# A change to a kernel

A Trainium2 kernel in raw Bass. Each change is traced through the code before it is run; then its result is given, and at the end why.

## The inputs

From the reference program:

~~~python
kernel_name = 'mk_gnn_preln_d4_gnn_r64_a3c9f1'
~~~

The reference program's inputs, by name, type and shape:

~~~text
x: float32 [100000, 16]
src: int32 [50000]
dst: int32 [50000]
edge_attr_2: float32 [50000, 2]
edge_type_8: int32 [50000]
edge_weight: float32 [50000]
L0_gnn_weight: float32 [4, 4, 16, 16]
L1_gnn_pre_w1: float32 [16, 256]
L1_gnn_pre_b1: float32 [256]
L1_gnn_pre_w2: float32 [256, 256]
L1_gnn_pre_b2: float32 [256]
L1_gnn_conv_w: float32 [256, 256]
L1_gnn_conv_b: float32 [256]
L1_gnn_post_w1: float32 [512, 256]
L1_gnn_post_b1: float32 [256]
L1_gnn_post_w2: float32 [256, 16]
L1_gnn_post_b2: float32 [16]
L2_gnn_W1: float32 [8, 16, 32]
L2_gnn_root1: float32 [16, 32]
L2_gnn_b1: float32 [32]
L2_gnn_W2: float32 [8, 32, 16]
L2_gnn_root2: float32 [32, 16]
L2_gnn_b2: float32 [16]
~~~

## The kernel

This version passes the check below. Parts that the changes do not touch are left out, as marked.

~~~python
from contextlib import ExitStack
import concourse.bass as bass
from concourse import mybir
P = 128
NODES, EDGES, F, F2, HID, RELS, BASIS, STEPS = 100000, 50000, 16, 32, 256, 8, 4, 4
NODE_PARTS = 125
NODE_COLS = NODES // NODE_PARTS
COLS = 392
SLOTS = COLS * P
GROUP, RING = 8, 7
BODY = GROUP * RING
TURNS = COLS // BODY
FULL_PARTS = EDGES // COLS
REST = EDGES - FULL_PARTS * COLS
REC = 8
LO_BITS = 9
LO, HI = 1 << LO_BITS, 256
PAD_KEY = 196 << LO_BITS
# ... lines 19 to 24 left out
fp32, fp16, bf16, i32 = mybir.dt.float32, mybir.dt.float16, mybir.dt.bfloat16, mybir.dt.int32
# ... lines 26 to 28 left out
class Chain:
    def __init__(self, eng, sem, turn=None, per_turn=0, before=0):
        self.eng, self.sem, self.n = eng, sem, before
        self.turn, self.per_turn = turn, per_turn
    def do(self, ins):
        ins.then_inc(self.sem, 1)
        self.n += 1
        return self
    def sync(self):
        base = 0 if self.turn is None else self.turn * self.per_turn
        self.eng.wait_ge(self.sem, base + self.n)
class Phase:
    spent = []
    MOST = 32
    def __init__(self, nc, name):
        self.nc, self.name, self.ctx, self.own = nc, name, ExitStack(), []
# ... lines 45 to 51 left out
    def sb(self, name, shape, dt=fp32):
        return self.ctx.enter_context(self.nc.sbuf_tensor(f"{self.name}_{name}", shape, dt))
    def ps(self, name, shape, dt=fp32):
        return self.ctx.enter_context(self.nc.psum_tensor(f"{self.name}_{name}", shape, dt))
    def sem(self, name):
        sem = self.ctx.enter_context(self.nc.semaphore(f"{self.name}_{name}"))
        self.own.append(sem.num)
        return sem
    def block(self):
        return self.ctx.enter_context(self.nc.Block())
# ... lines 62 to 66 left out
        def _(sp):
            first = 0
            for n in range(1, len(nums) + 1):
                if n == len(nums) or nums[n] != nums[n - 1] + 1:
                    sp.sem_clear(range(nums[first], nums[n - 1] + 1))
                    first = n
class PoolRing:
    def __init__(self, ctx, nc, name="all"):
        self.sems = [ctx.enter_context(nc.semaphore(f"pool_dma_{name}{g}")) for g in range(RING)]
        self.before = [0] * RING
    def done(self, eng, slot, count):
        eng.wait_ge(self.sems[slot], self.before[slot] + count)
    def end_phase(self, slots, count):
        for g in slots:
            self.before[g] += count
def node_rows(dram):
    return dram.rearrange("(p j) f -> p (j f)", p=NODE_PARTS)
def node_dma(eng, out, in_, sem):
    eng.dma_start(out[0:112], in_[0:112]).then_inc(sem, 16)
    eng.dma_start(out[112:NODE_PARTS], in_[112:NODE_PARTS]).then_inc(sem, 16)
def turns(eng, body, count=TURNS):
# ... lines 88 to 90 left out
class NormSteps:
    def __init__(self, ph, nc, s, piece, add_table, out_table):
        N = NODE_PARTS
        self.nc, self.s, self.piece = nc, s, piece
        self.src = add_table
        self.dst = node_rows(out_table)
# ... lines 97 to 102 left out
        self.landed, self.used, self.own, self.centred, self.squared, self.varied, self.rooted, self.done, self.stored, self.tick = (
            ph.sem("norm_" + n) for n in ("landed", "used", "own", "centred", "squared", "varied", "rooted", "done", "stored", "tick"))
# ... lines 105 to 108 left out
    def store(self, sp, i):
        w = self.piece * F
        sp.wait_ge(self.done, i + 1)
        node_dma(sp, self.dst[:, bass.ds(i * w, w)], self.h[:], self.stored)
    def dve(self, dve, i):
# ... lines 114 to 127 left out
        def total():
# ... lines 129 to 131 left out
            dve.sem_inc(self.tick, 1)
            nc.vector.tensor_reduce(self.mean[:], by_node(x), AX, ALU.add).then_inc(self.own, 1)
        def centre():
            dve.wait_ge(self.own, OWN * i + 2)
            wait(dve, self.done, i)
# ... lines 137 to 146 left out
        def finish():
            dve.wait_ge(self.own, OWN * i + 7)
            wait(dve, self.stored, 32 * i)
            nc.vector.scalar_tensor_tensor(out=by_node(self.h[:]), in0=by_node(self.cent[:]), scalar=0.0,
                                           in1=spread(self.inv[:]), op0=ALU.max, op1=ALU.mult).then_inc(self.done, 1)
# ... lines 152 to 161 left out
        nc = self.nc
        def square():
            act.wait_ge(self.centred, i + 1)
            wait(act, self.varied, i)
            nc.scalar.activation(self.square[:], self.cent[:], ACT.Square).then_inc(self.squared, 1)
        def root():
            act.wait_ge(self.varied, i + 1)
            nc.scalar.activation(self.root[:], self.var[:], ACT.Sqrt).then_inc(self.rooted, 1)
        return [square, root]
def wait(eng, sem, value):
    if not isinstance(value, int) or value > 0:
        eng.wait_ge(sem, value)
def setup_phase(nc, d, s):
    with Phase(nc, "su") as ph:
        keys = {n: ph.sb(n, [P, COLS], i32) for n in ("src", "dst", "typ")}
        wts = ph.sb("wts", [P, COLS])
        attr = ph.sb("attr", [P, COLS, 2])
# ... lines 179 to 193 stand in the diff
            nc.gpsimd.affine_select(out=tri[:], in_=tri[:], compare_op=ALU.is_gt, fill=0.0,
# ... lines 195 to 263 stand in the diff
            c.do(nc.vector.tensor_reduce(any_fall[:], falls[:], AX, ALU.max))
            c.sync()
            nc.vector.tensor_copy(any16[:], any_fall[:]).then_inc(found, 1)
            dve.wait_ge(counted, 1)
            c.do(nc.vector.tensor_copy(flag[:], total_ps[0:1, 0:1]))
            c.sync()
        @block.tensor
        def _(pe):
            pe.wait_ge(found, 1)
            nc.tensor.matmul(total_ps[:, 0:1], s["ones16"][:], any16[:], start=True, stop=True).then_inc(counted, 1)
def histogram_phase(nc, s, name, rec, scratch):
    with Phase(nc, name) as ph:
        ki = ph.sb("ki", [P, COLS], i32)
        digit = {"lo": ph.sb("lo", [P, COLS], i32), "hi": ph.sb("hi", [P, COLS], i32)}
        part = {n: ph.sb(n, [P, COLS], i32) for n in ("lo_a", "lo_b", "hi_a", "hi_b")}
        width = {"lo_a": 16, "lo_b": 32, "hi_a": 16, "hi_b": 16}
        hot = {n: ph.sb(n + "_hot", [P, BODY, w], fp16) for n, w in width.items()}
        zero16 = ph.sb("zero16", [P, 32], fp16)
        count_ps = {n: ph.ps(n + "_count", [16, 512]) for n in ("lo", "hi")}
        count = {"lo": ph.sb("count_lo", [16, 32]), "hi": ph.sb("count_hi", [16, 16])}
        flat = {"lo": ph.sb("flat_lo", [P, LO]), "hi": ph.sb("flat_hi", [P, HI])}
        start = ph.sb("start", [P, LO])
        start_i = ph.sb("start_i", [P, LO], i32)
        each_i = ph.sb("each_i", [P, LO], i32)
        over_i = ph.sb("over_i", [P, LO], i32)
        hot_built, hot_used, counted, flattened = ph.sem("hot_built"), ph.sem("hot_used"), ph.sem("counted"), ph.sem("flattened")
        own, taken, peown = ph.sem("own"), ph.sem("taken"), ph.sem("peown")
        split = {"lo": 32, "hi": 16}
        block = ph.block()
        @block.vector
        def _(dve):
            c = Chain(dve, own)
            c.do(nc.vector.tensor_copy(ki[:], rec[:, :, 0]))
            c.do(nc.vector.memset(zero16[:], 0.0))
            c.sync()
            c.do(nc.vector.tensor_scalar(digit["lo"][:], ki[:], LO - 1, None, ALU.bitwise_and))
# ... lines 300 to 303 left out
            c.do(nc.vector.tensor_scalar(part["lo_a"][:], digit["lo"][:], 5, None, ALU.logical_shift_right))
            c.do(nc.vector.tensor_scalar(part["lo_b"][:], digit["lo"][:], 31, None, ALU.bitwise_and))
            c.do(nc.vector.tensor_scalar(part["hi_a"][:], digit["hi"][:], 4, None, ALU.logical_shift_right))
            c.do(nc.vector.tensor_scalar(part["hi_b"][:], digit["hi"][:], 15, None, ALU.bitwise_and))
# ... lines 308 to 317 left out
            dve.wait_ge(counted, 1)
# ... lines 319 to 334 left out
        def _(pe):
# ... lines 336 to 351 left out
            last.then_inc(counted, 1)
        @block.sync
        def _(sp):
            sp.wait_ge(taken, 2)
            sp.dma_start(scratch["lo"].rearrange("(a b) -> a b", a=16), count["lo"][:]).then_inc(peown, 16)
            sp.dma_start(scratch["hi"].rearrange("(a b) -> a b", a=16), count["hi"][:]).then_inc(peown, 16)
            sp.wait_ge(peown, 32)
            sp.dma_start(flat["lo"][:], scratch["lo"].partition_broadcast(P)).then_inc(flattened, 16)
            sp.dma_start(flat["hi"][:], scratch["hi"].partition_broadcast(P)).then_inc(flattened, 16)
            sp.wait_ge(flattened, 32)
def zero_tables(sp, s, zeroed):
    n = 0
    for table in s["zero_tables"]:
        rows = node_rows(table)
        piece = 3200 if rows.shape[1] % 3200 == 0 else 3400
        for a in range(0, rows.shape[1], piece):
            node_dma(sp, rows[:, a:a + piece], s["zero"][0:NODE_PARTS, 0:piece], zeroed)
            n += 32
    for row in s["zero_rows"]:
# ... lines 371 to 376 stand in the diff
        hot = ph.sb("hot", [P, NO, buckets], fp16)
        away = ph.sb("away", [P, 2, buckets], fp16)
        seen = ph.sb("seen", [P, NO, buckets], fp16)
        junk = ph.sb("junk", [P, NJ, buckets])
        digit = ph.sb("digit", [P, COLS // SHARE])
        rank = ph.sb("rank", [P, RING, GROUP])
        rank_i = ph.sb("rank_i", [P, GROUP], i32)
        row_i = ph.sb("row_i", [P, GROUP], i32)
        col_i = ph.sb("col_i", [P, GROUP], i32)
        place = ph.sb("place", [P, RING, GROUP], i32)
        data = ph.sb("data", [P, RING, GROUP * REC])
        sums = ph.ps("sums", [P, NO, 512])
        hot_by_act, hot_by_dve, seen_added = ph.sem("hot_by_act"), ph.sem("hot_by_dve"), ph.sem("seen_added")
        summed, rank_read = ph.sem("summed"), ph.sem("rank_read")
        away_ok, made = ph.sem("away_ok"), ph.sem("made")
        placed, staged, turn_sem, own = ph.sem("placed"), ph.sem("staged"), ph.sem("turn"), ph.sem("own")
        ring = s["ring"]
# ... lines 394 to 398 left out
        block = ph.block()
        def wait_hot(eng, t, k):
            if k % SHARE == SHARE - 1:
                eng.wait_ge(hot_by_dve, t * (BODY // SHARE) + k // SHARE + 1)
            else:
                eng.wait_ge(hot_by_act, t * (BODY // SHARE * (SHARE - 1)) + k // SHARE * (SHARE - 1) + k % SHARE + 1)
        @block.vector
        def _(dve):
# ... lines 407 to 446 left out
            def index_steps(c, t, g, j, first_turn):
                def whole():
                    if not first_turn:
                        ring.done(dve, g, 16 * GROUP * t)
                    dve.wait_ge(rank_read, t * BODY + j + 1)
                    if first:
                        c.do(nc.vector.tensor_copy(rank_i[:], rank[:, g, :]))
                    else:
                        nc.vector.tensor_copy(place[:, g, :], rank[:, g, :]).then_inc(placed, 1)
# ... lines 456 to 466 left out
        def _(pe):
            def sum_columns(t, first_turn):
                for k in range(BODY):
# ... lines 470 to 474 left out
                    dst = sums[:, b, 0:buckets]
                    nc.tensor.matmul(dst, s["ones16"][:], seen[:, b, :], start=True, stop=False)
                    nc.tensor.matmul(dst, s["earlier16"][:], hot[:, b, :], start=False, stop=True).then_inc(summed, 1)
            turns(pe, sum_columns)
        @block.scalar
        def _(act):
# ... lines 481 to 484 left out
            def columns(t, first_turn):
# ... lines 486 to 494 left out
                for n, k in enumerate(mine):
# ... lines 496 to 498 left out
                    if k % GROUP == 0:
                        if not first_turn:
                            ring.done(act, g, 16 * GROUP * t)
                        nc.scalar.copy(data[:, g, :].rearrange("p (k w) -> p k w", w=REC),
                                       rec[:, bass.ds(t * BODY + g * GROUP, GROUP), :]).then_inc(staged, 1)
# ... lines 504 to 513 left out
            def _(sp):
                aside(sp)
        if norm:
            @block.sync
            def _(sp):
                norm.store(sp, 0)
                turns(sp, lambda t, first: norm.store(sp, t + 1))
                sp.wait_ge(norm.stored, 32 * (TURNS + 1))
        @block.gpsimd
        def _(pool):
            def move(t, first_turn):
                for g in range(RING):
                    pool.wait_ge(placed, RING * t + g + 1)
                    pool.sem_inc(turn_sem, 1)
                    pool.wait_ge(staged, RING * t + g + 1)
                    pool.sem_inc(turn_sem, 1)
                    for k in range(GROUP):
                        pool.indirect_dma_start(
                            out=out, out_offset=bass.IndirectOffsetOnAxis(ap=place[:, g, k:k + 1], axis=0),
                            in_=data[:, g, k * REC:(k + 1) * REC], in_offset=None).then_inc(ring.sems[g], 16)
# ... lines 534 to 537 left out
def reload_phase(nc, s, name, rec, table):
    with Phase(nc, name) as ph:
        loaded, own = ph.sem("loaded"), ph.sem("own")
        ki = ph.sb("ki", [P, COLS], i32)
        block = ph.block()
        @block.sync
        def _(sp):
            sp.dma_start(rec[:], table.rearrange("(p j) w -> p j w", j=COLS)).then_inc(loaded, 16)
        @block.vector
        def _(dve):
            dve.wait_ge(loaded, 16)
            c = Chain(dve, own)
            c.do(nc.vector.tensor_copy(ki[:], rec[:, :, 0]))
            c.sync()
            c.do(nc.vector.tensor_scalar(ki[:], ki[:], LO_BITS, None, ALU.logical_shift_right))
            c.sync()
            c.do(nc.vector.tensor_scalar(s["minus_hi"][:], ki[:], -1.0, None, ALU.mult))
            c.sync()
def enter_phase(nc):
    with Phase(nc, "enter") as ph:
        entered = ph.sem("entered")
        block = ph.block()
        @block.sync
        def _(sp):
            sp.sem_inc(entered, 1)
        @block.gpsimd
        def _(pool):
            pool.wait_ge(entered, 1)
        @block.scalar
        def _(act):
            act.wait_ge(entered, 1)
        @block.vector
        def _(dve):
            dve.wait_ge(entered, 1)
        @block.tensor
        def _(pe):
            pe.wait_ge(entered, 1)
def sort_records(nc, s, n, rec, scratch, halfway, out, aside=None, normed=None):
# ... lines 576 to 579 left out
def order_phase(nc, s, name, table, o, payload):
    with Phase(nc, name) as ph:
        rec = ph.sb("rec", [P, COLS, REC])
        before, after = ph.sb("before", [P, REC]), ph.sb("after", [P, REC])
        key = o["key"]
# ... lines 585 to 587 left out
        cleared, loaded, own, flags, turned = (ph.sem(n) for n in ("cleared", "loaded", "own", "flags", "turned"))
        block = ph.block()
        rows = table.rearrange("(p j) w -> p j w", j=COLS)
        @block.sync
        def _(sp):
            sp.dma_start(rec[:], rows).then_inc(loaded, 16)
            sp.wait_ge(cleared, 2)
            sp.dma_start(before[1:P, :], rows[0:P - 1, COLS - 1, :]).then_inc(loaded, 16)
            sp.dma_start(after[0:P - 1, :], rows[1:P, 0, :]).then_inc(loaded, 16)
        @block.vector
        def _(dve):
            nc.vector.memset(before[:], -1.0).then_inc(cleared, 1)
            nc.vector.memset(after[:], -1.0).then_inc(cleared, 1)
            dve.wait_ge(loaded, 48)
# ... lines 602 to 605 left out
            c.do(nc.vector.tensor_copy(o["other"][:], rec[:, :, 1]))
# ... lines 607 to 621 left out
            dve.sem_inc(flags, 1)
# ... lines 623 to 627 left out
        def _(pe):
            pe.wait_ge(flags, 1)
            nc.tensor.transpose(flag_ps[:, 0, :], flag[:, 0, :], s["ident"][:])
            nc.tensor.transpose(flag_ps[:, 1, :], flag[:, 1, :], s["ident"][:]).then_inc(turned, 1)
# ... lines 632 to 636 left out
        before = 0.0 if first else msgs[:, bass.ds(t * BODY - 1, 1), f]
# ... lines 638 to 640 left out
def message_phase(nc, s, name, table, fin, o, wpad, weights, fout, msgs):
# ... lines 642 to 647 left out
    with Phase(nc, name) as ph:
        idx = ph.sb("idx", [P, RING, GROUP], i32)
        rows = ph.sb("rows", [P, RING, GROUP * fin])
# ... lines 651 to 655 left out
        bank_full, scaled, summed, tick = ph.sem("bank_full"), ph.sem("scaled"), ph.sem("summed"), ph.sem("tick")
        scanned, gather = ph.sem("scanned"), o["gather"]
        ring = s["ring"]
        block = ph.block()
        @block.gpsimd
        def _(pool):
            def fetch(t, first):
                for g in range(RING):
                    pool.wait_ge(staged, RING * t + g + 1)
                    pool.sem_inc(tick, 1)
                    if not first:
                        pool.wait_ge(turned, RING * (t - 1) + g + 1)
                        pool.sem_inc(tick, 1)
                    for k in range(GROUP):
                        pool.indirect_dma_start(
                            out=rows[:, g, k * fin:(k + 1) * fin], out_offset=None, in_=table,
                            in_offset=bass.IndirectOffsetOnAxis(ap=idx[:, g, k:k + 1], axis=0)).then_inc(ring.sems[g], 16)
# ... lines 673 to 694 left out
                        last = nc.tensor.transpose(rows_ps[:, n * P:(n + 1) * P], rows[:, g, n * P:(n + 1) * P], s["ident"][:])
# ... lines 696 to 728 left out
def carry_phase(nc, s, name, o, msgs, width):
    with Phase(nc, name) as ph:
# ... lines 731 to 735 left out
        own, scanned, turned, chained, back = (ph.sem(n) for n in ("own", "scanned", "turned", "chained", "back"))
        block = ph.block()
        w = width
        @block.vector
        def _(dve):
# ... lines 741 to 745 left out
            dve.sem_inc(scanned, 1)
# ... lines 747 to 751 left out
            dve.sem_inc(chained, 1)
# ... lines 753 to 760 left out
        def _(pe):
            pe.wait_ge(scanned, 1)
            nc.tensor.transpose(last_ps[0:w, 0:P], msgs[:, COLS - 1, 0:w], s["ident"][:]).then_inc(turned, 1)
            pe.wait_ge(chained, 1)
            nc.tensor.transpose(carry_ps[:, 0:w], carry_t[0:w, :], s["ident"][0:w, 0:w]).then_inc(back, 1)
def write_phase(nc, s, name, o, msgs, width, table, beside=None):
    with Phase(nc, name) as ph:
        idx = ph.sb("idx", [P, RING, GROUP], i32)
        data = ph.sb("data", [P, RING, GROUP * width])
        staged, tick = ph.sem("staged"), ph.sem("tick")
        ring = s["ring"]
        block = ph.block()
# ... lines 773 to 775 left out
        def _(act):
            def stage(t, first):
                for g in range(RING):
                    if not first:
                        ring.done(act, g, 16 * GROUP * t)
                    col = bass.ds(t * BODY + g * GROUP, GROUP)
                    nc.scalar.copy(idx[:, g, :], o["write"][:, col]).then_inc(staged, 1)
                    nc.scalar.copy(data[:, g, :].rearrange("p (k w) -> p k w", w=width), msgs[:, col, :]).then_inc(staged, 1)
            turns(act, stage)
        @block.gpsimd
        def _(pool):
            def put(t, first):
                for g in range(RING):
                    pool.wait_ge(staged, 2 * (RING * t + g + 1))
                    pool.sem_inc(tick, 1)
                    for k in range(GROUP):
                        pool.indirect_dma_start(
                            out=table, out_offset=bass.IndirectOffsetOnAxis(ap=idx[:, g, k:k + 1], axis=0),
                            in_=data[:, g, k * width:(k + 1) * width], in_offset=None,
                            bounds_check=NODES - 1, oob_is_err=False).then_inc(ring.sems[g], 16)
# ... lines 796 to 799 left out
def norm_phase(nc, s, name, add_table, out_table):
# ... lines 801 to 803 left out
    N = NODE_PARTS
    with Phase(nc, name) as ph:
# ... lines 806 to 811 left out
        own, centred, squared, varied, rooted, done = (ph.sem(n) for n in ("own", "centred", "squared", "varied", "rooted", "done"))
        landed = [ph.sem(f"landed{b}") for b in range(2)]
        stored = [ph.sem(f"stored{b}") for b in range(2)]
        used = ph.sem("used")
        block = ph.block()
        src = None if add_table is None else node_rows(add_table)
        dst = node_rows(out_table)
# ... lines 819 to 821 left out
        def _(sp):
            for i in range(NP):
                if src is not None:
                    if i >= 2:
                        sp.wait_ge(used, i - 1)
                    node_dma(sp, add[:, i % 2, :], src[:, i * PIECE * wa:(i + 1) * PIECE * wa], landed[i % 2])
        @block.vector
        def _(dve):
# ... lines 830 to 845 left out
            def scale(i):
# ... lines 847 to 861 left out
                if i >= 2:
                    dve.wait_ge(stored[i % 2], 32 * (i // 2))
# ... lines 864 to 866 left out
                nc.vector.scalar_tensor_tensor(out=res[:, :, 0:F], in0=by_node(cent[:, i % 2, :]), scalar=0.0,
                                               in1=spread(inv[:]), op0=ALU.max, op1=ALU.mult).then_inc(done, 1)
                dve.wait_ge(done, i + 1)
# ... lines 870 to 875 left out
        def _(act):
# ... lines 877 to 880 left out
            for i in range(NP):
# ... lines 882 to 885 left out
                act.wait_ge(done, i + 1)
                node_dma(act, dst[:, i * PIECE * wh:(i + 1) * PIECE * wh], h[:, i % 2, :], stored[i % 2])
            for b in range(2):
                act.wait_ge(stored[b], 32 * ((NP + 1 - b) // 2))
def basis_phase(nc, s, attr, basis, place):
    B = BASIS
    with Phase(nc, "hat") as ph:
# ... lines 893 to 897 left out
        own, set_, far, near = ph.sem("own"), ph.sem("set"), ph.sem("far"), ph.sem("near")
        block = ph.block()
        @block.vector
        def _(dve):
            dve.wait_ge(numbered, 1)
            nc.vector.tensor_copy(place, place_i[:])
            for u in range(B):
                nc.vector.memset(shift[:, u:u + 1], 1.0 - u * 2.0 / (B - 1)).then_inc(set_, 1)
            dve.wait_ge(near, 1)
            nc.vector.tensor_tensor(basis[:].rearrange("p e (u v) -> p e u v", v=B),
                                    hat[:, 0, :, :].unsqueeze(3).to_broadcast([P, COLS, B, B]),
                                    hat[:, 1, :, :].unsqueeze(2).to_broadcast([P, COLS, B, B]), ALU.mult).then_inc(own, 1)
            dve.wait_ge(own, 1)
        @block.gpsimd
        def _(pool):
            nc.gpsimd.iota(place_i[:], pattern=[[1, COLS]], base=1, channel_multiplier=COLS).then_inc(numbered, 1)
        @block.scalar
        def _(act):
            act.wait_ge(set_, B)
            for a in range(2):
                for u in range(B):
                    nc.scalar.activation(away[:, a, :, u], attr[:, :, a], ACT.Abs, bias=shift[:, u:u + 1]).then_inc(far, 1)
            act.wait_ge(far, 2 * B)
            nc.scalar.activation(hat[:], away[:], ACT.Relu, bias=s["ones"][:, 0:1], scale=-(B - 1) / 2.0).then_inc(near, 1)
def pad_phase(nc, name, tiles, places):
    with Phase(nc, name) as ph:
        zeroed, loaded = ph.sem("zeroed"), ph.sem("loaded")
        block = ph.block()
        @block.vector
        def _(dve):
            for tile in tiles:
                nc.vector.memset(tile, 0.0).then_inc(zeroed, 1)
        @block.sync
        def _(sp):
            sp.wait_ge(zeroed, len(tiles))
            for place, source in places:
                sp.dma_start(place, source).then_inc(loaded, 16)
            if places:
                sp.wait_ge(loaded, 16 * len(places))
def split_steps(nc, x, stack):
    part = lambda a, n: stack[:, :, a * F:(a + n) * F].rearrange("p c (n f) -> p c n f", f=F)
# ... lines 939 to 944 left out
class Split:
    def __init__(self, eng, own, done):
        self.eng, self.own, self.done = eng, own, done
    def start(self, steps, count):
        self.steps, self.count, self.n = steps, count, 0
    def step(self):
        last = len(self.steps) - 1
        wait(self.eng, self.own, last * self.count + self.n)
        ins = self.steps[self.n]()
        ins.then_inc(self.own if self.n < last else self.done, 1)
# ... lines 955 to 958 left out
def split_phase(nc, name, rows, width, loads, out, copies, ones=None):
    with Phase(nc, name) as ph:
        full = ph.sb("full", [rows, width])
        parts = ph.sb("parts", [rows, 3, width], bf16)
        loaded, own, split, laid = (ph.sem(n) for n in ("loaded", "own", "split", "laid"))
        block = ph.block()
        @block.sync
        def _(sp):
            for columns, source in loads:
                sp.dma_start(full[:, columns], source).then_inc(loaded, 16)
            sp.wait_ge(split, 1)
            for n in range(copies):
                sp.dma_start(out[rows * n:rows * (n + 1), :], parts[:, n % 3, :]).then_inc(laid, 16)
            sp.wait_ge(laid, 16 * copies)
        @block.vector
        def _(dve):
            if ones is not None:
                nc.vector.memset(ones, 1.0)
            dve.wait_ge(loaded, 16 * len(loads))
# ... lines 978 to 984 left out
            dve.sem_inc(split, 1)
def fold_phase(nc, s, d, w):
    H2 = HID // P
    with Phase(nc, "fold") as ph:
# ... lines 989 to 996 left out
        loaded, turned, copied, made, own = (ph.sem(n) for n in ("loaded", "turned", "copied", "made", "own"))
        block = ph.block()
# ... lines 999 to 1003 left out
        def _(sp):
            for tile, m in mats:
                sp.dma_start(tile, m.rearrange("(h p) o -> p h o", p=P)).then_inc(loaded, 16)
            for tile, v in vecs:
                for h in range(H2):
                    sp.dma_start(tile[:, h:h + 1], v[h * P:(h + 1) * P].rearrange("(p a) -> p a", a=1)).then_inc(loaded, 16)
            sp.wait_ge(loaded, 16 * (4 + 4 * H2))
# ... lines 1011 to 1015 left out
                    last = nc.tensor.transpose(turn_ps[:, k, i * P:(i + 1) * P], pre[:, i, k * P:(k + 1) * P], s["ident"][:])
# ... lines 1017 to 1031 left out
        def _(dve):
            dve.wait_ge(turned, 1)
            nc.vector.tensor_copy(pre_t[:], turn_ps[:]).then_inc(copied, 1)
            dve.wait_ge(made, 1)
            for m, n in enumerate(("msg", "self")):
                nc.vector.tensor_copy(w[n][:], prod_ps[n][:])
                nc.vector.tensor_tensor(w[n + "_b"][:], bias_ps[:, m * H2:(m + 1) * H2], bias[n][:], ALU.add)
def node_mlp_phase(nc, s, w, add_table, table, out, tiles, idx, edge_rows):
# ... lines 1040 to 1043 left out
    with Phase(nc, "nmlp") as ph:
        norm = NormSteps(ph, nc, s, R5 * NCHUNK, add_table, table)
        rows = norm.h[:].rearrange("p (k w) -> p k w", k=R5)
# ... lines 1047 to 1056 left out
        back, back_ok, tick = ph.sem("back"), ph.sem("back_ok"), ph.sem("tick")
        split, own = ph.sem("split"), ph.sem("own")
        idx_staged = ph.sem("idx_staged")
        ring = s["ring"]
        block = ph.block()
        dst = node_rows(out)
# ... lines 1063 to 1068 left out
        def _(sp):
            norm.load(sp, 0)
            norm.load(sp, 1)
            norm.store(sp, 0)
            def move(t):
                norm.load(sp, t + 1)
                norm.store(sp, t)
            with sp.Fori(1, NT - 1) as t:
                move(t)
            norm.store(sp, NT - 1)
            sp.wait_ge(norm.stored, 32 * NT)
# ... lines 1080 to 1122 left out
                    last = nc.tensor.transpose(back_ps[0:N, g * P:(g + 1) * P], res[:, g * N:(g + 1) * N], s["ident"][:])
# ... lines 1124 to 1262 left out
        made, out, landed, turned, own = (ph.sem(n) for n in ("made", "out", "landed", "turned", "own"))
        block = ph.block()
# ... lines 1265 to 1267 left out
            c.do(nc.vector.tensor_scalar(clamped[:], o["key"][:], float(NODES - 1), None, ALU.min))
# ... lines 1269 to 1277 left out
        def _(sp):
            sp.wait_ge(made, 1)
            for a, src in enumerate((o["other"], clamped, o["write"])):
                sp.dma_start(flats[a].rearrange("(p j) -> p j", j=COLS), src[:]).then_inc(out, 16)
            sp.dma_start(same_flat.rearrange("(p j) -> p j", j=COLS), same16[:]).then_inc(out, 16)
            sp.wait_ge(out, 64)
            for a in range(3):
                sp.dma_start(back[:, a, :, :], flats[a].rearrange("(b q p) -> q b p", q=Q, p=P)).then_inc(landed, 16)
            sp.wait_ge(landed, 48)
        @block.tensor
        def _(pe):
            pe.wait_ge(landed, 48)
            for a in range(3):
                for b in range(B):
                    last = nc.tensor.transpose(turned_ps[:, a, b * Q:(b + 1) * Q], back[:, a, b, :], s["ident"][0:Q, 0:Q])
            last.then_inc(turned, 1)
def edge_mlp_phase(nc, s, w, table, tiles, same_flat, out, idx, rows):
# ... lines 1295 to 1323 left out
    with Phase(nc, "emlp") as ph:
# ... lines 1325 to 1335 left out
        staged, tick, turned, rows_ok = ph.sem("staged"), ph.sem("tick"), ph.sem("turned"), ph.sem("rows_ok")
# ... lines 1337 to 1339 left out
        own = {n: ph.sem("own_" + n) for n in "mz"}
        ring = s["ring"]
        same_in = ph.sem("same_in")
        block = ph.block()
        side = {"m": 0, "z": 1}
        @block.sync
        def _(sp):
            def load(t, first):
                for b in range(2):
                    c = 2 * t + b
                    wait(sp, scanned, PIECES * c)
                    sp.dma_start(same[:], same_flat[bass.ds(c * E, E)].partition_broadcast(P)).then_inc(same_in, 16)
            turns(sp, load)
        @block.gpsimd
        def _(pool):
            def put(c, b):
                pool.wait_ge(back_ok, c + 1)
                pool.sem_inc(tick, 1)
                for k in range(CHUNK):
                    pool.indirect_dma_start(
                        out=out, out_offset=bass.IndirectOffsetOnAxis(ap=idx_out[:, b, k:k + 1], axis=0),
                        in_=res_rows[:, b, k * F:(k + 1) * F], in_offset=None,
                        bounds_check=NODES - 1, oob_is_err=False).then_inc(ring.sems[4 + b], 16)
            def fetch(kind, c, b):
                e = side[kind]
                pool.wait_ge(staged, c + 1)
                pool.sem_inc(tick, 1)
                if not isinstance(c, int) or c >= 2:
                    pool.wait_ge(split[kind], c - 1)
                    pool.sem_inc(tick, 1)
                for k in range(CHUNK):
                    pool.indirect_dma_start(
                        out=rows[:, b, e, k * F:(k + 1) * F], out_offset=None, in_=table,
                        in_offset=bass.IndirectOffsetOnAxis(ap=idx[:, b, e, k:k + 1], axis=0)).then_inc(ring.sems[2 * b + e], 16)
# ... lines 1374 to 1506 left out
        def _(dve):
# ... lines 1508 to 1587 left out
            dve.sem_inc(staged, 1)
# ... lines 1589 to 1598 left out
def count_beside(nc, s, o, kind, inverse, ph, block):
    R = RELS
    hot = ph.sb("hot", [P, COLS, R])
    seen = ph.sb("seen", [P, COLS, R])
    after = ph.sb("after", [P, COLS])
# ... lines 1604 to 1608 left out
    own, ready, turned, chained, back = (ph.sem("count_" + n) for n in ("own", "ready", "turned", "chained", "back"))
    @block.vector
    def _(dve):
# ... lines 1612 to 1616 left out
        c.do(nc.vector.tensor_scalar(in_last[:], o["key"][:], o["key"][:, COLS - 1:COLS], None, ALU.is_equal))
# ... lines 1618 to 1624 left out
        dve.sem_inc(ready, 1)
# ... lines 1626 to 1630 left out
        dve.sem_inc(chained, 1)
# ... lines 1632 to 1644 left out
        dve.sem_inc(ready, 1)
# ... lines 1646 to 1650 left out
        dve.sem_inc(chained, 1)
# ... lines 1652 to 1665 left out
    def _(pe):
        for n in range(2):
            pe.wait_ge(ready, n + 1)
            col = COLS - 1 if n == 0 else 0
            nc.tensor.transpose(edge_ps[:, 0:P], seen[:, col, :], s["ident"][:]).then_inc(turned, 1)
            pe.wait_ge(chained, n + 1)
            nc.tensor.transpose(carry_ps[:, 0:R], carry_t[:], s["ident"][0:R, 0:R]).then_inc(back, 1)
# ... lines 1673 to 1676 left out
        block = ph.block()
        @block.vector
        def _(dve):
            nc.vector.tensor_tensor(hot[:], s["iota"][:, 0:RELS].unsqueeze(1).to_broadcast([P, COLS, RELS]),
                                    kind[:].unsqueeze(2).to_broadcast([P, COLS, RELS]), ALU.is_equal).then_inc(hot_built, 1)
            dve.wait_ge(hot_built, 1)
            nc.vector.tensor_tensor(weights[:], hot[:], inverse[:].unsqueeze(2).to_broadcast([P, COLS, RELS]), ALU.mult)
def node_relation_phase(nc, s, w, table, agg, mid_table):
# ... lines 1685 to 1687 left out
    with Phase(nc, "nrel") as ph:
        rows = ph.sb("rows", [N, R5, W1])
# ... lines 1690 to 1698 left out
        mid_turned, mid_t_ok, out_made, out_ok, tick = (ph.sem(n) for n in ("mid_turned", "mid_t_ok", "out_made", "out_ok", "tick"))
        landed = [ph.sem(f"landed{k}") for k in range(R5)]
        ring = s["ring"]
        block = ph.block()
        src, agg_rows, dst = node_rows(table), node_rows(agg), node_rows(mid_table)
# ... lines 1704 to 1715 left out
        def _(sp):
            def load(t, first):
                for k in range(R5):
                    wait(sp, mid_sum, R5 * (t - 1) + k + 1)
                    node_dma(sp, rows[:, k, :], src[:, bass.ds((t * R5 + k) * W1, W1)], landed[k])
                    node_dma(sp, sums[:, k, :], agg_rows[:, bass.ds((t * R5 + k) * W2, W2)], landed[k])
            turns(sp, load, NT)
# ... lines 1723 to 1816 left out
        def _(pool):
            def store(t, first):
                for k in range(R5):
                    pool.wait_ge(mid_ok, R5 * t + k + 1)
                    pool.sem_inc(tick, 1)
                    pool.dma_start(dst[:, bass.ds((t * R5 + k) * W2, W2)], mid[:, k, :]).then_inc(ring.sems[k], 16)
            turns(pool, store, NT)
            for k in range(R5):
                ring.done(pool, k, 16 * NT)
    s["ring"].end_phase(range(5), 16 * (NODE_COLS // NCHUNK // 5))
def propagate_phase(nc, s, name, table, gather, weight, o, msgs, next_gather=None):
    width = F if next_gather is None else F + 1
    with Phase(nc, name) as ph:
        idx = ph.sb("idx", [P, RING, GROUP], i32)
        rows = ph.sb("rows", [P, RING, GROUP * width])
        staged, used, tick, scaled, scanned = (ph.sem(n) for n in ("staged", "used", "tick", "scaled", "scanned"))
        ring = s["ring"]
        block = ph.block()
        @block.gpsimd
        def _(pool):
            def fetch(t, first):
                for g in range(RING):
                    pool.wait_ge(staged, RING * t + g + 1)
                    pool.sem_inc(tick, 1)
                    if not first:
                        pool.wait_ge(used, RING * (t - 1) + g + 1)
                        pool.sem_inc(tick, 1)
                    for k in range(GROUP):
                        pool.indirect_dma_start(
                            out=rows[:, g, k * width:(k + 1) * width], out_offset=None, in_=table,
                            in_offset=bass.IndirectOffsetOnAxis(ap=idx[:, g, k:k + 1], axis=0)).then_inc(ring.sems[g], 16)
            turns(pool, fetch)
        @block.scalar
        def _(act):
            for g in range(RING):
                nc.scalar.copy(idx[:, g, :], gather[:, g * GROUP:(g + 1) * GROUP]).then_inc(staged, 1)
            def stage(t, first):
                for g in range(RING):
                    ring.done(act, g, 16 * GROUP * (t + 1))
                    nc.scalar.copy(idx[:, g, :], gather[:, bass.ds((t + 1) * BODY + g * GROUP, GROUP)]).then_inc(staged, 1)
            turns(act, stage)
# ... lines 1858 to 1872 left out
def keep_phase(nc, name, msgs, table):
    with Phase(nc, name) as ph:
        stored = ph.sem("stored")
        block = ph.block()
        @block.sync
        def _(sp):
            sp.dma_start(table[1:1 + SLOTS, :].rearrange("(p j) f -> p j f", j=COLS), msgs[:, :, 0:F]).then_inc(stored, 16)
            sp.wait_ge(stored, 16)
def finish_phase(nc, s, table, out):
    PARTS, N = 5, NODE_PARTS
    W = NODE_COLS * F // PARTS
    with Phase(nc, "fin") as ph:
        add = ph.sb("add", [N, PARTS, W])
        summed, stored = ph.sem("summed"), ph.sem("stored")
        landed = [ph.sem(f"landed{i}") for i in range(PARTS)]
        block = ph.block()
        src, dst = node_rows(table), node_rows(out)
        @block.sync
        def _(sp):
            for i in range(PARTS):
                node_dma(sp, add[:, i, :], src[:, i * W:(i + 1) * W], landed[i])
            for i in range(PARTS):
                sp.wait_ge(summed, i + 1)
                node_dma(sp, dst[:, i * W:(i + 1) * W], add[:, i, :], stored)
            sp.wait_ge(stored, 32 * PARTS)
        @block.vector
        def _(dve):
            for i in range(PARTS):
                dve.wait_ge(landed[i], 32)
                nc.vector.tensor_tensor(add[:, i, :], s["x"][0:N, i * W:(i + 1) * W], add[:, i, :], ALU.add).then_inc(summed, 1)
def graph_kernel(nc, d, out):
    ctx = ExitStack()
    internal = lambda name, shape, dt=fp32: nc.dram_tensor(name, shape, dt, kind="Internal").ap()
    tables = {n: internal("t_" + n, (NODES, w)) for n, w in
# ... lines 1907 to 1909 left out
    scratch = {"lo": internal("count_lo", (LO,)), "hi": internal("count_hi", (HI,))}
    sorted_once, sorted_src, sorted_dst = (internal(n, (SLOTS, REC)) for n in ("sorted_once", "sorted_src", "sorted_dst"))
    flats = [internal(f"flat{a}", (SLOTS,)) for a in range(3)]
    same_flat = internal("same_flat", (SLOTS,), bf16)
    with ctx:
        def sb(name, shape, dt=fp32, to=ctx):
            return to.enter_context(nc.sbuf_tensor(name, shape, dt))
        Phase.spent.clear()
        s = dict(ring=PoolRing(ctx, nc), ident=sb("ident", [P, P]), ident16=sb("ident16", [P, P], bf16), ones=sb("ones", [P, LO]), iota=sb("iota", [P, 32]), x=sb("x_nodes", [P, NODE_COLS * F]),
                 zero_tables=[tables[n] for n in ("agg0", "agg2", "agg3", "y4")], zero_rows=[t[0:1, :] for t in steps])
        s["place"] = sb("place", [P, NODE_COLS])
        orders = []
        for n in "ba":
            orders.append(dict(
                same=sb(n + "_same", [P, COLS]),
                first=sb(n + "_first", [P, COLS]), write=sb(n + "_write", [P, COLS]),
                gather=sb(n + "_gather", [P, COLS + BODY], i32), goes_on=sb(n + "_goes_on", [P, 1]),
                cross=sb(n + "_cross", [F2, P]), span=sb(n + "_span", [F2, P])))
        by_dst, by_src = orders
        weight = sb("weight", [P, COLS])
        kind, inverse = sb("kind", [P, COLS]), sb("inverse", [P, COLS])
        by_dst.update(key=sb("b_key", [P, COLS]), other=sb("b_other", [P, COLS]))
        early = ctx.enter_context(ExitStack())
        by_src.update(key=sb("a_key", [P, COLS], fp32, early), other=sb("a_other", [P, COLS], fp32, early))
        attr = sb("attr", [P, COLS, 2], fp32, early)
        with ExitStack() as part:
            t = lambda name, shape, dt=fp32: sb(name, shape, dt, part)
# ... lines 1937 to 1949 stand in the diff
                enter_phase(nc)
                sort_records(nc, dict(s, ring=PoolRing(ctx, nc, "general")), "b", s["rec_b"], scratch, sorted_once, sorted_dst)
        order_phase(nc, s, "order_a", sorted_src, by_src, [(weight[:], 2), (attr[:], (3, 5))])
        order_phase(nc, s, "order_b", sorted_dst, by_dst, [(kind[:], 2)])
        with ExitStack() as part:
            t = lambda name, shape, dt=fp32: sb(name, shape, dt, part)
            msgs = t("msgs0", [P, COLS, F + 1])
            half = part.enter_context(ExitStack())
            basis, wpad = sb("basis", [P, COLS, BASIS * BASIS], fp32, half), sb("wpad0", [P, 8, 256], fp32, half)
            basis_phase(nc, s, attr, basis, msgs[:, :, F])
            flat_w = d["L0_gnn_weight"].rearrange("u v i o -> i (u v) o")
            pad_phase(nc, "pad0", [wpad[:]],
                      [(wpad[F * q:F * (q + 1), q, :].rearrange("p (k o) -> p k o", o=F), flat_w) for q in range(8)])
            message_phase(nc, s, "msg0", tables["h0"], F, by_src, wpad, basis, F, msgs)
            half.close()
            carry_phase(nc, s, "scan0", by_src, msgs, F)
# ... lines 1966 to 1968 left out
        with ExitStack() as part:
            t = lambda name, shape, dt=fp32: sb(name, shape, dt, part)
# ... lines 1971 to 1975 left out
            for q in range(8):
                rows = slice(F * q, F * (q + 1))
                for h in range(2):
                    places.append((w["post_w2"][:, h, q, rows], d["L1_gnn_post_w2"][h * P:(h + 1) * P, :]))
                places.append((w["post_b2"][rows, :], d["L1_gnn_post_b2"].rearrange("(p a) -> p a", a=1)))
            pad_phase(nc, "pad1", [w["post_w2"][:]], places)
            split_phase(nc, "wsplit", F, HID, [(slice(0, HID), d["L1_gnn_pre_w1"])], w["stack"], 8)
            tiles = [t(f"tile_{a}", [P, COLS + BODY], i32) for a in ("src", "dst", "write")]
            tile_order_phase(nc, s, "tiles", by_dst, flats, same_flat, tiles)
            idx, edge_rows = t("edge_idx", [P, 2, 2, CHUNK], i32), t("edge_rows", [P, 2, 2, CHUNK * F])
# ... lines 1986 to 1988 left out
        with ExitStack() as part:
            t = lambda name, shape, dt=fp32: sb(name, shape, dt, part)
# ... lines 1991 to 2052 left out
~~~

## The check

Each version is built for the chip and then run in the instruction-level simulator with its race detector on. The run must end, and the outputs must be finite and agree with the reference within bounds. A version can fail by a data race, a semaphore race, a deadlock, NaN or inf, wrong values, a read of memory that it has not written, or a refusal by the build. The simulator fills memory that was never written with NaN and refuses most reads of bytes that still belong to an earlier tile.

## Change 1, to the kernel above

~~~diff
--- before.py
+++ after.py
@@ -179,15 +179,37 @@
         iota_i = ph.sb("iota_i", [P, LO], i32)
         row_i = ph.sb("row_i", [P, 1], i32)
         tri = ph.sb("tri", [P, P])
-        filled, loaded, masked = ph.sem("filled"), ph.sem("loaded"), ph.sem("masked")
+        filled, masked = ph.sem("filled"), ph.sem("masked")
+        loaded = {n: ph.sem("loaded_" + n) for n in ("src", "dst", "typ", "wts", "attr")}
+        rest = {n: ph.sem("rest_" + n) for n in ("after", "src", "dst", "typ", "wts", "attr")}
         own, vown = ph.sem("own"), ph.sem("vown")
         block = ph.block()
+        full = FULL_PARTS * COLS
+        flat = {"src": (keys["src"], d["src"]), "dst": (keys["dst"], d["dst"]), "typ": (keys["typ"], d["edge_type_8"]),
+                "wts": (wts, d["edge_weight"])}
+        ea = d["edge_attr_2"]
+        def whole(eng, n):
+            tile, dram = flat[n]
+            eng.dma_start(tile[0:FULL_PARTS, :], dram[0:full].rearrange("(p j) -> p j", j=COLS)).then_inc(loaded[n], 16)
         @block.gpsimd
         def _(pool):
             nc.gpsimd.memset(s["ident"][:], 0.0).then_inc(own, 1)
             nc.gpsimd.memset(tri[:], 1.0).then_inc(own, 1)
             nc.gpsimd.iota(iota_i[:], pattern=[[1, LO]], base=0, channel_multiplier=0).then_inc(masked, 1)
             nc.gpsimd.iota(row_i[:], pattern=[[0, 1]], base=0, channel_multiplier=1).then_inc(masked, 1)
+            for m, n in enumerate(("dst", "src", "typ", "wts")):
+                tile, dram = flat[n]
+                pool.wait_ge(filled, m + 2)
+                pool.sem_inc(own, 1)
+                if m == 0:
+                    pool.dma_start(s["after"][FULL_PARTS - 1:FULL_PARTS, :],
+                                   d["dst"][full:full + 2].rearrange("(p j) -> p j", p=1)).then_inc(rest["after"], 16)
+                pool.dma_start(tile[FULL_PARTS:FULL_PARTS + 1, 0:REST],
+                               dram[full:EDGES].rearrange("(p j) -> p j", p=1)).then_inc(rest[n], 16)
+            pool.wait_ge(filled, 6)
+            pool.sem_inc(own, 1)
+            pool.dma_start(attr[FULL_PARTS:FULL_PARTS + 1, 0:REST, :],
+                           ea[full:EDGES, :].rearrange("(p j) w -> p j w", p=1)).then_inc(rest["attr"], 16)
             pool.wait_ge(own, 2)
             nc.gpsimd.affine_select(out=s["ident"][:], in_=s["ident"][:], compare_op=ALU.not_equal, fill=1.0,
                                     base=0, pattern=[[-1, P]], channel_multiplier=1).then_inc(masked, 1)
@@ -195,69 +217,76 @@
                                     base=0, pattern=[[1, P]], channel_multiplier=-1).then_inc(masked, 1)
         @block.vector
         def _(dve):
+            nc.vector.memset(s["after"][:], PAD_KEY).then_inc(filled, 1)
+            nc.vector.memset(keys["dst"][:], PAD_KEY).then_inc(filled, 1)
             nc.vector.memset(keys["src"][:], PAD_KEY).then_inc(filled, 1)
-            nc.vector.memset(keys["dst"][:], PAD_KEY).then_inc(filled, 1)
             nc.vector.memset(keys["typ"][:], 0).then_inc(filled, 1)
             nc.vector.memset(wts[:], 0.0).then_inc(filled, 1)
             nc.vector.memset(attr[:], 0.0).then_inc(filled, 1)
             c = Chain(dve, vown)
-            c.do(nc.vector.memset(s["zero"][:], 0.0))
+            c.do(nc.vector.memset(s["rec_b"][:], 0.0))
             c.do(nc.vector.memset(s["rec_a"][:], 0.0))
-            c.do(nc.vector.memset(s["rec_b"][:], 0.0))
             c.do(nc.vector.memset(s["ones16"][:], 1.0))
             c.do(nc.vector.memset(s["ones"][:], 1.0))
+            c.sync()
+            dve.wait_ge(loaded["dst"], 16)
+            dve.wait_ge(rest["dst"], 16)
+            nc.vector.tensor_copy(s["rec_b"][:, :, 0], keys["dst"][:])
+            nc.vector.tensor_scalar(s["rec_a"][:, :, 1], keys["dst"][:], float(NODES - 1), None, ALU.min)
+            dve.wait_ge(loaded["src"], 16)
+            dve.wait_ge(rest["src"], 16)
+            nc.vector.tensor_copy(s["rec_a"][:, :, 0], keys["src"][:])
+            nc.vector.tensor_scalar(s["rec_b"][:, :, 1], keys["src"][:], float(NODES - 1), None, ALU.min)
+            dve.wait_ge(loaded["typ"], 16)
+            dve.wait_ge(rest["typ"], 16)
+            nc.vector.tensor_copy(s["rec_b"][:, :, 2], keys["typ"][:])
+            dve.wait_ge(loaded["wts"], 16)
+            dve.wait_ge(rest["wts"], 16)
+            nc.vector.tensor_copy(s["rec_a"][:, :, 2], wts[:])
+            dve.wait_ge(loaded["attr"], 16)
+            dve.wait_ge(rest["attr"], 16)
+            nc.vector.tensor_copy(s["rec_a"][:, :, 3:5], attr[:])
             dve.wait_ge(masked, 4)
             nc.vector.tensor_copy(s["row"][:], row_i[:])
             nc.vector.tensor_copy(s["ident16"][:], s["ident"][:])
             nc.vector.tensor_copy(s["iota"][:], iota_i[:, 0:32])
             nc.vector.tensor_copy(s["iota16"][:], iota_i[:])
             nc.vector.tensor_copy(s["earlier16"][:], tri[:])
-            dve.wait_ge(loaded, 16 * 12)
-            c.sync()
-            for rec, key, other in (("rec_a", "src", "dst"), ("rec_b", "dst", "src")):
-                nc.vector.tensor_copy(s[rec][:, :, 0], keys[key][:])
-                nc.vector.tensor_scalar(s[rec][:, :, 1], keys[other][:], float(NODES - 1), None, ALU.min)
-            nc.vector.tensor_copy(s["rec_a"][:, :, 2], wts[:])
-            nc.vector.tensor_copy(s["rec_a"][:, :, 3:5], attr[:])
-            nc.vector.tensor_copy(s["rec_b"][:, :, 2], keys["typ"][:])
+            nc.vector.memset(s["zero"][:], 0.0)
+            dve.wait_ge(rest["after"], 16)
+        @block.scalar
+        def _(act):
+            act.wait_ge(filled, 6)
+            whole(act, "wts")
+            act.dma_start(attr[0:FULL_PARTS, :, :], ea[0:full, :].rearrange("(p j) w -> p j w", j=COLS)).then_inc(loaded["attr"], 16)
         @block.sync
         def _(sp):
-            sp.wait_ge(filled, 5)
-            full = FULL_PARTS * COLS
-            for tile, dram in ((keys["src"], d["src"]), (keys["dst"], d["dst"]), (keys["typ"], d["edge_type_8"]),
-                               (wts, d["edge_weight"])):
-                sp.dma_start(tile[0:FULL_PARTS, :], dram[0:full].rearrange("(p j) -> p j", j=COLS)).then_inc(loaded, 16)
-                sp.dma_start(tile[FULL_PARTS:FULL_PARTS + 1, 0:REST],
-                             dram[full:EDGES].rearrange("(p j) -> p j", p=1)).then_inc(loaded, 16)
-            ea = d["edge_attr_2"]
-            sp.dma_start(attr[0:FULL_PARTS, :, :], ea[0:full, :].rearrange("(p j) w -> p j w", j=COLS)).then_inc(loaded, 16)
-            sp.dma_start(attr[FULL_PARTS:FULL_PARTS + 1, 0:REST, :],
-                         ea[full:EDGES, :].rearrange("(p j) w -> p j w", p=1)).then_inc(loaded, 16)
-            x_rows = node_rows(d["x"])
-            node_dma(sp, s["x"][0:NODE_PARTS, :], x_rows, loaded)
-            sp.wait_ge(loaded, 16 * 12)
+            sp.wait_ge(filled, 1)
+            sp.dma_start(s["after"][0:FULL_PARTS - 1, :],
+                         d["dst"][COLS:full].rearrange("(p j) -> p j", j=COLS)[:, 0:2]).then_inc(s["after_in"], 16)
+            for m, n in enumerate(("dst", "src", "typ")):
+                sp.wait_ge(filled, m + 2)
+                whole(sp, n)
+            node_dma(sp, s["x"][0:NODE_PARTS, :], node_rows(d["x"]), s["x_in"])
 def descent_phase(nc, s, flag, sorted_dst):
     with Phase(nc, "desc") as ph:
-        after = ph.sb("after", [P, REC])
         falls = ph.sb("falls", [P, COLS])
         any_fall = ph.sb("any_fall", [P, 1])
         any16 = ph.sb("any16", [P, 1], fp16)
+        after = ph.sb("after", [P, 1])
         total_ps = ph.ps("total_ps", [P, 8])
-        padded, loaded, stored, own, found, counted = (ph.sem(n) for n in ("padded", "loaded", "stored", "own", "found", "counted"))
+        own, found, counted = (ph.sem(n) for n in ("own", "found", "counted"))
         block = ph.block()
         key = s["rec_b"][:, :, 0]
         @block.sync
         def _(sp):
-            rows = sorted_dst.rearrange("(p j) w -> p j w", j=COLS)
-            sp.dma_start(rows, s["rec_b"][:]).then_inc(stored, 16)
-            sp.wait_ge(stored, 16)
-            sp.wait_ge(padded, 1)
-            sp.dma_start(after[0:P - 1, :], rows[1:P, 0, :]).then_inc(loaded, 16)
+            sp.dma_start(sorted_dst.rearrange("(p j) w -> p j w", j=COLS), s["rec_b"][:]).then_inc(s["dst_out"], 16)
         @block.vector
         def _(dve):
-            nc.vector.memset(after[:], PAD_KEY).then_inc(padded, 1)
-            dve.wait_ge(loaded, 16)
             c = Chain(dve, own)
+            dve.wait_ge(s["after_in"], 16)
+            c.do(nc.vector.tensor_copy(after[:], s["after"][:, 0:1]))
+            c.sync()
             c.do(nc.vector.tensor_tensor(falls[:, 0:COLS - 1], key[:, 0:COLS - 1], key[:, 1:COLS], ALU.is_gt))
             c.do(nc.vector.tensor_tensor(falls[:, COLS - 1:COLS], key[:, COLS - 1:COLS], after[:, 0:1], ALU.is_gt))
             c.sync()
@@ -371,6 +400,8 @@
         sp.dma_start(row, s["zero"][0:1, 0:row.shape[1]]).then_inc(zeroed, 16)
         n += 16
     sp.wait_ge(zeroed, n)
+    sp.wait_ge(s["dst_out"], 16)
+    sp.wait_ge(s["x_in"], 32)
 def sort_pass(nc, s, name, rec, minus_digit, base, buckets, out, first, aside=None, normed=None):
     NO, SHARE, NJ = 8, 4, 4
     with Phase(nc, name) as ph:
@@ -1937,13 +1968,15 @@
             s.update(zero=t("zero", [P, 3400]), iota16=t("iota16", [P, LO], fp16), earlier16=t("earlier16", [P, P], fp16), ones16=t("ones16", [P, P], fp16),
                      rec_a=t("rec_a", [P, COLS, REC]), rec_b=t("rec_b", [P, COLS, REC]), minus_lo=t("minus_lo", [P, COLS]),
                      minus_hi=t("minus_hi", [P, COLS]), row=t("row", [P, 1]),
-                     base_lo=t("base_lo", [P, LO], fp16), base_hi=t("base_hi", [P, HI], fp16))
+                     base_lo=t("base_lo", [P, LO], fp16), base_hi=t("base_hi", [P, HI], fp16), after=t("after", [P, 2], i32),
+                     x_in=part.enter_context(nc.semaphore("x_in")), dst_out=part.enter_context(nc.semaphore("dst_out")),
+                     after_in=part.enter_context(nc.semaphore("after_in")))
             setup_phase(nc, d, s)
             flag = t("flag", [1, 1], i32)
             descent_phase(nc, s, flag, sorted_dst)
             zeroed = part.enter_context(nc.semaphore("zeroed"))
             sort_records(nc, s, "a", s["rec_a"], scratch, sorted_once, sorted_src, lambda sp: zero_tables(sp, s, zeroed), tables["h0"])
-            Phase.spent.append(zeroed.num)
+            Phase.spent += [zeroed.num, s["x_in"].num, s["dst_out"].num, s["after_in"].num]
             recycle(nc)
             unsorted = nc.values_load(flag[0:1, 0:1])
             with nc.If(unsorted != 0):
~~~

### Trace

1. The diff, hunk by hunk.
- Hunk 1a: `loaded` becomes five semaphores, one per tensor; six `rest` semaphores are added; `whole(eng, n)` loads partitions 0:127.
- Hunk 1b: the Pool queue issues six tail DMAs (`s["after"]` row 126, and partition 127 of five tiles), each group behind `wait_ge(filled, ...)` and `sem_inc(own, 1)`, placed before `pool.wait_ge(own, 2)`.
- Hunk 2a: DVE memsets six tiles on `filled`, waits per tensor, and moves the `zero` memset to the end.
- Hunk 2b: a new ACT block loads `wts` and `attr`; SP loads `s["after"]` rows 0:126 on `after_in`, three keys, and `x` on `x_in`.
- Hunk 2c: `descent_phase` takes `after` [P, 1] from `s["after"]`, and stores `rec_b` on `dst_out` with no wait in the phase.
- Hunk 3: `zero_tables` waits for `dst_out` 16 and `x_in` 32.
- Hunk 4: allocates `after` [P, 2] i32 and three semaphores, and lists them as spent.

2. Constants. FULL_PARTS = 50000 // 392 = 127, full = 49784, REST = 216, PAD_KEY = 100352. The new SBUF is 8 bytes per partition, so no space sum is needed. The phase holds 2 + 5 + 6 + 2 = 15 semaphores, under `MOST = 32`.

3. `filled`. One engine increments it, in the order after (1), dst (2), src (3), typ (4), wts (5), attr (6). SP waits for 1 before writing `s["after"]`, then for 2, 3, 4 before dst, src, typ. Pool waits for 2, 3, 4, 5 for dst, src, typ, wts, then 6 for attr; its write of `s["after"]` row 126 stands behind the wait for 2. ACT waits for 6 before wts and attr. Every load follows the memset of its tile.

4. `own` on Pool. The lines, in order:
- `memset(s["ident"][:], 0.0).then_inc(own, 1)`
- `memset(tri[:], 1.0).then_inc(own, 1)`
- loop trips m = 0, 1, 2, 3: `pool.wait_ge(filled, m + 2)`, `pool.sem_inc(own, 1)`
- `pool.wait_ge(filled, 6)`, `pool.sem_inc(own, 1)`
- `pool.wait_ge(own, 2)`, then the two `affine_select` calls that read and write `ident` and `tri`.

Before the change, `own` had two increments in all, both on memset completion, so the value 2 meant both tiles were filled. Now it has 2 + 4 + 1 = 7. Does the value 2 still mean that? The five `sem_inc` precede the wait in the same stream and alone give 5. Trip 0 gives 1, trip 1 gives 2, trip 3 gives 4, the attr step gives 5. The threshold is passed with no memset increment counted.

5. Are the `sem_inc` ordered behind the memsets' completion? The Trainium skill, page "PSUM — Partial Sum Buffer", states that semaphore operations run on the sequencer, which waits only for earlier instructions to be dispatched, not completed. The waits on `filled` order Pool against DVE's memsets and say nothing of Pool's own. No other line waits for the two Pool memsets. So `wait_ge(own, 2)` can be met by two memset increments, by one of each kind, or by two sequencer increments. In the rest of the kernel, Pool's spacer increments go to `tick` or `turn_sem`, and no printed line waits on either; here the spacer shares the semaphore that a wait uses. The wait is ambiguous on every schedule, as a property of the program.

6. What lies behind that wait. With the wait emptied, `affine_select` on `ident` reads what the memset wrote with only Pool program order between them. The Trainium skill, page "GPSIMD Engine Reference", warns that consecutive Pool instructions are no barrier between the Q7 cores. The memory hazard on `ident` and `tri` therefore follows, but one instruction after the wait itself.

7. DVE reads of the loaded tiles. Each copy waits for `loaded[n]` 16 and `rest[n]` 16, and each of these semaphores carries one DMA. `c.sync()` (vown 4) puts the memsets of `rec_a` and `rec_b` before the column writes, which hit different columns. `masked` still totals 4: two iotas, two selects. These reads are closed by their own waits.

8. `s["after"]`. SP's source `d["dst"][392:49784]` has 49392 = 126 × 392 elements, so rows 0..125 get the first two keys of partitions 1..126, in runs of two elements. Pool's source `d["dst"][49784:49786]` fills row 126 with the first keys of partition 127. Row 127 keeps PAD_KEY from the memset. The shapes agree: [126, 2] and [1, 2], both i32 if `dst` is i32, as the load into `keys["dst"]` implies. The read in `descent_phase` stands behind `wait_ge(s["after_in"], 16)`, and row 126 behind `wait_ge(rest["after"], 16)` on the same DVE stream. The copy converts to fp32 exactly, since the values are below 2^24, and equals the old `rows[1:P, 0, 0]`.

9. Removed waits. The old `sp.wait_ge(loaded, 16 * 12)` covered `x`, and `sp.wait_ge(stored, 16)` covered the `rec_b` store. Both return in `zero_tables`, run as `aside` during sort "a". The printed lines of that sort work on `rec_a`; sort "b", which rewrites `rec_b` and `sorted_dst`, comes later. The call passes `tables["h0"]` as `normed`, and a norm step may read `s["x"]`. Which pass gets `aside` and which gets `normed` is in left-out lines 576 to 579, so no finding is drawn.

10. `zero` memset. It now has no increment and is read by SP's DMAs phases later. The passing code's last copies into `rec_a` and `rec_b` also rely on the end of the block. What the phase exit does is in left-out lines 45 to 51; this stays open and would be met later than step 5.

11. Deadlock. DVE's six `filled` increments wait on nothing; Pool, ACT and SP depend only on them; `own` reaches 2 always. No cycle exists.

12. Weighing. The counts, shapes and per-tensor waits hold. The fault shown by printed lines is `pool.wait_ge(own, 2)`, which seven increments from two unordered sources can meet; it comes in the first phase. The data race on `ident` and `tri` ranks second, since it arises only past that wait, and the open points of steps 9 and 10 come later. The forecast is a failure by a semaphore race on `own` in `setup_phase`.

Verdict before the run: it fails with a semaphore race (chance of passing: 17 in 100).

### Result

The version failed with a data race.

~~~text
RaceCondition: Single-core race (core 0)
READ(ident) without proper synchronization with prior op WRITE(ident) which is Pool instruction #5, but this READ is only synchronized with Pool instructions through #4.
Prior Instruction I-52 :  PL Memset out=[dt.float32@ident_set:[[128, 128], [1, 128]]] mode=Const constant=0  update:S[su_own]++1
Current Instruction I-73 :  PL TensorScalarAffineSelect out=[dt.float32@ident_set:[[128, 128], [1, 128]]] in=[R[Pool_val_1065353216_74], dt.float32@ident_set:[[128, 128], [1, 128]]] base=0 pattern=[[-1, 128]] channel_multiplier=1 compare_op=AluOpType.not_equal fill_value=nan  update:S[su_masked]++1
~~~

## Trying a fix

Step 4 found the fault: five `pool.sem_inc(own, 1)` satisfy `pool.wait_ge(own, 2)`. The message shows its memory side, anticipated in step 6: I-73, the `affine_select` on `ident`, is synchronized only through Pool #4, before the memset I-52, #5. The spacers need a semaphore nobody waits on.

~~~diff
--- before.py
+++ after.py
@@ -183,5 +183,5 @@
         loaded = {n: ph.sem("loaded_" + n) for n in ("src", "dst", "typ", "wts", "attr")}
         rest = {n: ph.sem("rest_" + n) for n in ("after", "src", "dst", "typ", "wts", "attr")}
-        own, vown = ph.sem("own"), ph.sem("vown")
+        own, vown, tick = ph.sem("own"), ph.sem("vown"), ph.sem("tick")
         block = ph.block()
         full = FULL_PARTS * COLS
@@ -201,5 +201,5 @@
                 tile, dram = flat[n]
                 pool.wait_ge(filled, m + 2)
-                pool.sem_inc(own, 1)
+                pool.sem_inc(tick, 1)
                 if m == 0:
                     pool.dma_start(s["after"][FULL_PARTS - 1:FULL_PARTS, :],
@@ -208,5 +208,5 @@
                                dram[full:EDGES].rearrange("(p j) -> p j", p=1)).then_inc(rest[n], 16)
             pool.wait_ge(filled, 6)
-            pool.sem_inc(own, 1)
+            pool.sem_inc(tick, 1)
             pool.dma_start(attr[FULL_PARTS:FULL_PARTS + 1, 0:REST, :],
                            ea[full:EDGES, :].rearrange("(p j) w -> p j w", p=1)).then_inc(rest["attr"], 16)
~~~

Only the two Pool memsets now increment `own`, so the value 2 means that `ident` and `tri` are both filled before either `affine_select`. The phase holds 16 semaphores instead of 15, below `MOST = 32`, and nothing waits on `tick`. The remaining risk is a fault hidden so far: the readers of `s["x"]`, `s["zero"]` or the stored `rec_b` rest on left-out lines. That risk is moderate. Chance of passing: 77 in 100.

The patched version stopped with an error in the simulator.

~~~text
RuntimeError: Attempt to update semaphore #119 tiles_own but it's being used by a software dma
~~~

### A second try, on top of the first

The first cause was right: the race on `ident` is gone, and a fault that it hid now shows. The message says that semaphore #119, then named `tiles_own`, was updated while it still counts as used by a software DMA. In the printed code, GpSimd DMAs otherwise increment only `ring.sems`, which `PoolRing` holds outside the phases. The change gave six Pool DMAs the phase semaphores `rest`, whose numbers `Phase` registers in `own`. Likely, as lines 45 to 51 are left out, #119 was one of these, recycled and given to `tile_order_phase`, which increments `own` by compute. The six DMAs need semaphores that are never reused for compute. The seven of `s["ring"]` suffice and are still zero. Each takes 16, which `end_phase` must record, since later waits add `before`.

~~~diff
--- before.py
+++ after.py
@@ -182,5 +182,5 @@
         filled, masked = ph.sem("filled"), ph.sem("masked")
         loaded = {n: ph.sem("loaded_" + n) for n in ("src", "dst", "typ", "wts", "attr")}
-        rest = {n: ph.sem("rest_" + n) for n in ("after", "src", "dst", "typ", "wts", "attr")}
+        rest = dict(zip(("after", "src", "dst", "typ", "wts", "attr"), s["ring"].sems))
         own, vown, tick = ph.sem("own"), ph.sem("vown"), ph.sem("tick")
         block = ph.block()
@@ -1973,4 +1973,5 @@
                      after_in=part.enter_context(nc.semaphore("after_in")))
             setup_phase(nc, d, s)
+            s["ring"].end_phase(range(6), 16)
             flag = t("flag", [1, 1], i32)
             descent_phase(nc, s, flag, sorted_dst)
~~~

Each of the first six ring semaphores receives one DMA's 16 in the setup phase, its DVE wait still asks for 16, and later `ring.done` calls add the recorded 16. The setup phase drops from 16 semaphores of its own to 10. A left-out wait that uses a ring semaphore without `before` would break, but `before` already grows between phases. The run got as far as `tile_order_phase`, so few hidden faults remain likely. Chance of passing: 86 in 100.

The patched version passed the check.

The pass confirms both repairs as applied together; the version was not run on a chip. The patch cures the races at `own` and keeps the change whole; no printed DMA moves or gains a wait. The ring patch had no run without the `tick` patch. That #119 came from `rest` was a guess at the left-out recycling, which the pass fits but does not prove.

## Why change 1 failed

Two rules decide the case. The first comes from the race message: a Pool read of what an earlier Pool instruction wrote needs a wait or an explicit drain that covers the write's completion. Before the change `own` had only the two memset increments, so `pool.wait_ge(own, 2)` supplied that for `ident` and for `tri`. With five sequencer increments ahead of it, the wait covers neither; the gap at `tri` is the same, though the message does not name it.

The second comes from the simulator's error: it refuses an update, other than a further Pool DMA's, of a semaphore that still counts as used by a software DMA. That the refused update was a compute instruction's completion is inferred. Before the change the setup phase issued its loads from SP, so none of its semaphores was of that kind.

Harm on a chip is not settled and was not run. The Trainium skill, page "GPSIMD Engine Reference", measures stale reads only where a different core wrote the partitions. Both instructions name the same 128 partitions, so the simulator asks for more than that page states.

The trace in hindsight. The trace found the first cause but named the wrong class. Step 5 says "The wait is ambiguous on every schedule" and lists three ways of meeting it. That looks for the fault in which increments come first. By step 4's own count all five `sem_inc` precede the wait, so it is met whichever come first, and it orders nothing after the memsets. Step 12 then ranked the data race second "since it arises only past that wait", assuming without checking that such a wait is itself reported.

Step 6 overstates its page, whose warning concerns partitions that another core wrote. Step 2 counts semaphores against `MOST = 32`, whose use is not printed, and no step asks which kind of DMA increments them. Step 1 had listed the six Pool tail DMAs beside the six new `rest` semaphores, yet the second fault was missed. The other counts hold: 15 semaphores, 7 increments, 49392 = 126 × 392. The open points of steps 9 and 10 gave no fault in the run of the patched version, though their left-out lines stay unread.

To carry over. When a change adds `sem_inc` calls to a semaphore that a later wait of the same engine uses, count the `sem_inc` calls that precede the wait in that stream, leaving out the completion increments that the wait is meant to cover. If they alone reach the threshold, the wait covers none of those completions; fewer can still leave one uncovered. On Pool, where no other wait or explicit drain orders the guarded access, forecast a data race on it. When a change moves DMAs to the Pool queue, check also that their semaphores are not later reused for compute.
